# A change to a kernel

A Trainium2 kernel in raw Bass. Each change is traced through the code before it is run; then its result is given, and at the end why.

## The inputs

From the reference program:

~~~python
kernel_name = 'mk_cond_seq_d4_seqx_r4_28f910'
~~~

The reference program's inputs, by name, type and shape:

~~~text
x: float32 [64, 64, 512]
itok_B_1_2: int32 [64]
itok_B_17_1546: int32 [64]
_lenS: int32 [64]
L0_cond_W_down: float32 [3, 512, 256]
L0_cond_b_down: float32 [3, 256]
L0_cond_W_up: float32 [3, 256, 512]
L0_cond_b_up: float32 [3, 512]
L0_cond_gamma: float32 [3, 512]
L0_cond_beta: float32 [3, 512]
L1_cond_Wq: float32 [512, 512]
L1_cond_Wk: float32 [512, 512]
L1_cond_Wv: float32 [512, 512]
L1_cond_Wp: float32 [512, 512]
L1_cond_bp: float32 [512]
L1_cond_cW1: float32 [512, 2048]
L1_cond_cb1: float32 [2048]
L1_cond_cW2: float32 [2048, 512]
L1_cond_cb2: float32 [512]
L1_cond_mW1: float32 [1024, 2048]
L1_cond_mb1: float32 [2048]
L1_cond_mW2: float32 [2048, 512]
L1_cond_mb2: float32 [512]
L2_cond_W_down: float32 [3, 512, 256]
L2_cond_b_down: float32 [3, 256]
L2_cond_W_up: float32 [3, 256, 512]
L2_cond_b_up: float32 [3, 512]
L2_cond_gamma: float32 [3, 512]
L2_cond_beta: float32 [3, 512]
L3_cond_W_down: float32 [3, 512, 256]
L3_cond_b_down: float32 [3, 256]
L3_cond_W_up: float32 [3, 256, 512]
L3_cond_b_up: float32 [3, 512]
L3_cond_ln_w: float32 [3, 512]
L3_cond_ln_b: float32 [3, 512]
~~~

## The kernel

This version passes the check below. Parts that the changes do not touch are left out, as marked.

~~~python
from contextlib import ExitStack
import concourse.bass as bass
from concourse import mybir
F32 = mybir.dt.float32
F32R = mybir.dt.float32r
I32 = mybir.dt.int32
ALU = mybir.AluOpType
ACT = mybir.ActivationFunctionType
AX = mybir.AxisListType.X
P = 128
NSEQ = 64
LEN = 64
D = 512
KD = D // P
BN = 256
KB = BN // P
ROLES = 3
HID = 4 * D
CH = HID // D
GS = 8
NG = NSEQ // GS + ROLES - 1
SLOTS = NG * GS
GT = GS * LEN // P
# ... lines 24 to 26 left out
SBT = NSEQ * LEN // SB
TT = SBT // P
NH = SBT // 512
HT = TT // NH
XP = 4
# ... lines 32 to 35 left out
WROW = KD * BN + KB * D + KB
def product(pe, out, terms):
    last = None
    for i, ((lh, ll), (rh, rl)) in enumerate(terms):
        pe.matmul(out, lh, rh, start=(i == 0), stop=False)
        pe.matmul(out, lh, rl, start=False, stop=False)
        last = pe.matmul(out, ll, rh, start=False, stop=(i == len(terms) - 1))
    return last
def route(nc, consts, roles, codes, cb2):
    tab_src, tab_dst, tab_row, target_bias, ident = consts
    with ExitStack() as ctx:
        def sb(name, shape, dt=F32):
            return ctx.enter_context(nc.sbuf_tensor(name, shape, dt))
        def sem(name):
            return ctx.enter_context(nc.semaphore(name))
# ... lines 51 to 55 left out
        before = sb("before", [NSEQ, NSEQ])
# ... lines 57 to 60 left out
        place = sb("place", [NSEQ, ROLES])
# ... lines 62 to 79 left out
        ps_slot = ctx.enter_context(nc.psum_tensor("ps_slot", [P, 512], F32))
# ... lines 81 to 87 left out
        def _(sp):
            sp.dma_start(role_i[:], roles).then_inc(small_in, 16)
            sp.dma_start(codes_i[:], codes.broadcast_to([P, NSEQ])).then_inc(small_in, 16)
            sp.dma_start(cb2_sb[:], cb2).then_inc(small_in, 16)
        @block.gpsimd
        def _(pool):
            pool.memset(ident[:], 0.0).then_inc(made, 1)
# ... lines 95 to 114 left out
        def _(v):
            steps = [0]
            def step(ins):
                ins.then_inc(dve, 1)
                steps[0] += 1
                v.wait_ge(dve, steps[0])
# ... lines 121 to 131 left out
            step(v.tensor_scalar(up_r[:], up_i[:], -GS, None, ALU.bitwise_and))
            step(v.memset(base[:], 0.0))
            step(v.tensor_copy(base[:, 1:2], up_r[:, 0:1]))
            step(v.tensor_tensor(base[:, 2:3], base[:, 1:2], up_r[:, 1:2], ALU.add))
            step(v.tensor_tensor(place[:], base[:], ps_rank[:, 0:ROLES], ALU.add))
            step(v.tensor_tensor(placed[:], place[:], onehot[:], ALU.mult))
            step(v.reduce_sum(slot[:], placed[:], axis=AX))
            step(v.tensor_scalar(off_slot[:], iota_slot[:], -1.0, seq_off[:], ALU.mult, ALU.add))
            step(v.scalar_tensor_tensor(out=at_slot[:], in0=iota_slot[:], scalar=slot[:], in1=off_slot[:],
                                        op0=ALU.is_equal, op1=ALU.mult))
            step(v.tensor_copy(at_row[:], at_slot[:].rearrange("b (s a) -> b s a", a=1)
                               .broadcast_to([NSEQ, SLOTS, SROWS])))
            assert steps[0] == 19
            step(v.tensor_scalar(past1[:], iota_grp[:], base[0:1, 1:2], None, ALU.is_ge))
            step(v.tensor_scalar(past2[:], iota_grp[:], base[0:1, 2:3], None, ALU.is_ge))
            step(v.tensor_tensor(role_at[:], past1[:], past2[:], ALU.add))
            for layer in range(3):
                step(v.tensor_scalar(tab_row[:, layer * NG:(layer + 1) * NG], role_at[:],
                                     float(ROLES * layer), None, ALU.add))
            v.wait_ge(slots, 1)
            step(v.scalar_tensor_tensor(out=rows[:], in0=ps_slot[:, 0:NG], scalar=float(SROWS),
                                        in1=slot_rows[:], op0=ALU.mult, op1=ALU.add))
            step(v.tensor_copy(tab_dst[:, NG:2 * NG], rows[:]))
            for half in range(2):
                step(v.tensor_scalar(tab_src[:, half * NG:(half + 1) * NG], rows[:], float(NROWS - 1), None, ALU.min))
            step(v.tensor_copy(tab_dst[:, 0:NG], rows[:]))
        @block.tensor
        def _(pe):
            pe.wait_ge(made, 11)
            pe.wait_ge(dve, 3)
            pe.matmul(ps_rank[:, 0:ROLES], before[:], onehot[:], start=True, stop=True)
            pe.matmul(ps_rank[:, ROLES:2 * ROLES], ones[:], onehot[:], start=True, stop=True)\
                .then_inc(ranks, 1)
            pe.wait_ge(dve, 19)
            for n in range(NG):
                last = pe.matmul(ps_slot[:, n:n + 1], at_row[:, n * GS:(n + 1) * GS, :].rearrange("b s r -> b (s r)"),
                                 ones[:, 0:1], start=True, stop=True)
# ... lines 169 to 202 stand in the diff
        neg_mean = pair("neg_mean", [P, GT])
# ... lines 204 to 315 stand in the diff
                pe.wait_ge(fold_in[f], 32)
                for m in tiles:
# ... lines 318 to 543 stand in the diff
    w_raw = [w[:, 0:KD * D] for w in w_rows]
    NA, NBU, NC = 2 * CH + 1, 2 * CH + 1, CH
    TILES = KD * NH
    HTILES = 2 * CH * TILES
    with ExitStack() as ctx:
        place = [nc.sbuf_base]
        def sb(name, shape, dt=F32, at=None):
            size = 1
            for x in shape[1:]:
                size *= x
            if at is None:
                at = (place[0] + 31) // 32 * 32
                place[0] = at + 4 * size
                where[name] = at
            return nc.alloc_sbuf_tensor_at(name, shape, dt, offset=at)
        where = {}
        def sem(name):
            return ctx.enter_context(nc.semaphore(name))
        x_tok = sb("x_tok", [P, TT, D])
        base = x_tok[:].rearrange("p t n -> p (t n)")
        cms = base.rearrange("p (k n) -> p k n", k=KD)
        acc = sb("acc", [P, KD, SBT])
        xc_hi = sb("xc_hi", [P, KD, SBT], F32R)
        xc_lo = sb("xc_lo", [P, KD, SBT], F32R)
        o_hi = sb("o_hi", [P, KD, SBT], F32R, at=places["o_hi"])
        o_lo = sb("o_lo", [P, KD, SBT], F32R, at=places["o_lo"])
        h_hi = sb("h_hi", [P, KD, SBT], F32R)
        h_lo = sb("h_lo", [P, KD, SBT], F32R)
        a_hi = h_hi[:].rearrange("p k n -> p (k n)")[:, 0:KD * 512].rearrange("p (k n) -> p k n", k=KD)
        a_lo = h_lo[:].rearrange("p k n -> p (k n)")[:, 0:KD * 512].rearrange("p (k n) -> p k n", k=KD)
        yT = sb("yT", [P, KD, 512], at=where["h_hi"] + 4 * KD * 512)
        stage = sb("stage", [P, TT, D], at=where["h_lo"])
        w_hi = {s: sb(f"w_hi{s}", [P, KD, D], F32R) for s in "ABC"}
        w_lo = {s: sb(f"w_lo{s}", [P, KD, D], F32R, at=places["first_c"] if s == "C" else None) for s in "ABC"}
        g = [sb(f"g{i}", [P, 512]) for i in range(2)]
        probs = sb("probs", [P, HT, P])
        probsT = sb("probsT", [P, HT, P])
# ... lines 581 to 584 left out
        bias = sb("bias_cols", [P, 2 * HID // P + 2 * KD])
        cb1, mb1 = bias[:, 0:HID // P], bias[:, HID // P:2 * HID // P]
        bp, mb2 = bias[:, 2 * HID // P:2 * HID // P + KD], bias[:, 2 * HID // P + KD:]
        bank = [ctx.enter_context(nc.psum_tensor(f"bank{i}", [P, 512], F32)) for i in range(8)]
        x_in = [sem(f"x_in{i}") for i in range(XP)]
        bias_in = sem("bias_in")
        stored = [sem(f"stored{i}") for i in range(2)]
        hi_done = {s: sem(f"hi_done{s}") for s in "ABC"}
        lo_done = {s: sem(f"lo_done{s}") for s in "ABC"}
        tr_done = sem("tr_done")
        xraw_done = sem("xraw_done")
        xhi_done = sem("xhi_done")
        xlo_done = sem("xlo_done")
        y_mm = sem("y_mm")
        y_done = sem("y_done")
# ... lines 600 to 617 left out
        gelu_done = sem("gelu_done")
        hhi_done = sem("hhi_done")
        hlo_done = sem("hlo_done")
# ... lines 621 to 628 left out
        met = sem("met")
        def settled(eng):
            eng.sem_inc(met, 1)
# ... lines 632 to 635 left out
        def _(sp):
            def load_a(s, k, unit):
                sp.wait_ge(lo_done["A"], NA * s + k)
                sp.dma_start(w_raw[0], unit).then_inc(raw_in[0], 16)
            def load_bc(s, before_b, before_c, unit):
                sp.wait_ge(lo_done["B"], NBU * s + before_b)
                settled(sp)
                sp.wait_ge(lo_done["C"], NC * s + before_c)
                sp.dma_start(w_raw[1], unit).then_inc(raw_in[1], 16)
            def load_x(s):
                for i in range(XP):
                    sp.dma_start(x_tok[:, i * XT:(i + 1) * XT, :], src[bass.ds(s * SBT + i * XT * P, XT * P), :]
                                 .rearrange("(t p) n -> p t n", p=P)).then_inc(x_in[i], 16)
            sp.dma_start(bias[:], bias_cols).then_inc(bias_in, 16)
            load_x(0)
            for i, to in enumerate((fold_m, fold_v)):
                sp.wait_ge(raw_in[i], 16)
                sp.dma_start(to, w_raw[i]).then_inc(fold_stored, 16)
            sp.wait_ge(fold_stored, 32)
            def super_block(s, more):
# ... lines 656 to 660 left out
                for c in range(CH):
# ... lines 662 to 664 left out
                    if more and c == 0:
                        sp.wait_ge(sum_ready, TILES * s + TILES)
                        load_x(s + 1)
                for t in range(TT):
                    sp.wait_ge(fin_done, TT * s + TT + t + 1)
                    sp.dma_start(dst[bass.ds(s * SBT + t * P, P), :], stage[:, t, :]).then_inc(stored[t % 2], 16)
                for i in range(2):
                    sp.wait_ge(stored[i], 8 * TT * s + 8 * TT)
# ... lines 673 to 677 left out
        def _(pe):
# ... lines 679 to 682 left out
            def super_block(s):
                for t in range(TT):
                    if t % XT == 0:
                        pe.wait_ge(x_in[t // XT], 16 * s + 16)
                    pe.wait_ge(fin_done, TT * s + t + 1)
                    for k in range(KD):
                        last = pe.transpose(bank[t][:, k * P:(k + 1) * P], x_tok[:, t, k * P:(k + 1) * P], ident[:])
                    last.then_inc(tr_done, 1)
                def query(n):
                    pe.wait_ge(xlo_done, TT * s + HT * (n + 1))
                    for m in range(KD):
                        product(pe, bank[m][:], unit_terms("A", m, xc_hi, xc_lo, n)).then_inc(y_mm, 1)
                def scores(n):
                    pe.wait_ge(y_done, TILES * s + KD * (n + 1))
                    if n == 0:
                        pe.wait_ge(xlo_done, TT * s + HT + 1)
                    for i in range(HT):
                        t = HT * n + i
                        for k in range(KD):
                            last = pe.matmul(bank[4 + n][:, i * P:(i + 1) * P], yT[:, k, i * P:(i + 1) * P],
                                             acc[:, k, t * P:(t + 1) * P], start=(k == 0), stop=(k == KD - 1))
                    last.then_inc(s_mm, 1)
                def turn_probs(n):
                    pe.wait_ge(probs_done, 2 * NH * s + 2 * (n + 1))
                    for i in range(HT):
                        last = pe.transpose(bank[6 + n][:, i * P:(i + 1) * P], probs[:, i, :], ident[:])
                    last.then_inc(pt_mm, 1)
                def attend(n):
                    pe.wait_ge(pt_done, NH * s + n + 1)
                    for i in range(HT):
                        for k in range(KD):
                            last = pe.matmul(bank[i][:, k * P:(k + 1) * P], x_tok[:, HT * n + i, k * P:(k + 1) * P],
                                             probsT[:, i, :], start=True, stop=True)
                        last.then_inc(av_mm, 1)
# ... lines 717 to 737 left out
                def hidden(c, q, units):
                    n, j = q % NH, q // NH
                    if q >= 4:
                        pe.wait_ge(gelu_done, HTILES * s + TILES * c + q - 3)
                    product(pe, bank[q % 4][:], units(j, n)).then_inc(hid_mm, 1)
                def out_tiles(c, slot_b):
                    pe.wait_ge(lo_done["B"], slot_b)
                    for n in range(NH):
                        pe.wait_ge(hlo_done, HTILES * s + TILES * c + TILES - NH + 1 + n)
                        for m in range(KD):
# ... lines 748 to 750 left out
                            product(pe, bank[4 + r % 4][:], unit_terms("B", m, h_hi, h_lo, n)).then_inc(out_mm, 1)
# ... lines 752 to 758 left out
                with pe.Fori(0, CH) as c:
# ... lines 760 to 767 left out
                    for q in range(4):
# ... lines 769 to 771 left out
                        for i, ((lh, ll), (rh, rl)) in enumerate(unit_terms("C", j, xc_hi, xc_lo, n)):
                            pe.matmul(bank[q][:], lh, rh, start=False, stop=False)
                            pe.matmul(bank[q][:], lh, rl, start=False, stop=False)
                            last = pe.matmul(bank[q][:], ll, rh, start=False, stop=(i == KD - 1))
                        last.then_inc(hid_mm, 1)
# ... lines 777 to 780 left out
                for t in range(TT):
                    if t % HT == 0:
                        pe.wait_ge(acc_done, HTILES * (s + 1) - TILES + KD * (t // HT + 1))
                    for m in range(KD):
                        last = pe.transpose(bank[t][:, m * P:(m + 1) * P], acc[:, m, t * P:(t + 1) * P], ident[:])
                    last.then_inc(fin_mm, 1)
# ... lines 787 to 789 left out
        def _(act):
            def split(slot, n_raw, raw=None):
                i = 0 if slot == "A" else 1
                act.wait_ge(raw_in[i], 16 * n_raw)
                act.activation(w_hi[slot][:].rearrange("p k n -> p (k n)"), w_raw[i] if raw is None else raw, ACT.Copy).then_inc(hi_done[slot], 1)
            def super_block(s):
                nb = (NBU + NC) * s
                for t in range(TT):
                    act.wait_ge(tr_done, TT * s + t + 1)
                    tile = bank[t][:].rearrange("p (k t) -> p k t", k=KD)
                    act.activation(acc[:, :, t * P:(t + 1) * P], tile, ACT.Copy).then_inc(xraw_done, 1)
                    act.activation(xc_hi[:, :, t * P:(t + 1) * P], tile, ACT.Copy).then_inc(xhi_done, 1)
                def query(n):
                    for m in range(KD):
                        act.wait_ge(y_mm, TILES * s + KD * n + m + 1)
                        act.activation(yT[:, m, :], bank[m][:], ACT.Copy).then_inc(y_done, 1)
# ... lines 806 to 808 left out
                def turned(n):
# ... lines 810 to 816 left out
                def output(n):
                    for m in range(KD):
                        act.wait_ge(o_mm, TILES * s + KD * n + m + 1)
                        act.activation(o_hi[:, m, cols(n)], bank[4 + 2 * (m % 2)][:], ACT.Identity,
                                       bias=bp[:, m:m + 1]).then_inc(ohi_done, 1)
# ... lines 822 to 833 left out
                def chunk(c, bias_at):
                    for q in range(TILES):
                        n, j = q % NH, q // NH
                        at = HTILES * s + TILES * c + q + 1
# ... lines 838 to 841 left out
                        act.activation(g[q % 2][:], bank[q % 4][:], ACT.Gelu,
                                       bias=bias_at(j)).then_inc(gelu_done, 1)
# ... lines 844 to 867 left out
        def _(v):
# ... lines 869 to 873 left out
            def super_block(s):
# ... lines 875 to 878 left out
                def softmax(n):
                    v.wait_ge(s_mm, NH * s + n + 1)
                    at = NH * s + n
# ... lines 882 to 901 left out
                def attended(n):
                    for i in range(HT):
                        v.wait_ge(ahi_done, TT * s + HT * n + i + 1)
                        cs = slice(i * P, (i + 1) * P)
# ... lines 906 to 921 left out
                def hidden_lo(c):
                    for q in range(TILES):
                        n, j = q % NH, q // NH
                        v.wait_ge(hhi_done, HTILES * s + TILES * c + q + 1)
                        v.tensor_tensor(h_lo[:, j, cols(n)], g[q % 2][:], h_hi[:, j, cols(n)].bitcast(F32),
                                        ALU.subtract).then_inc(hlo_done, 1)
# ... lines 928 to 968 left out
        def _(pool):
# ... lines 970 to 985 left out
def build(nc, x, roles, codes, cb2, wqT, wkT, wvT, wp, w_packed, rows_packed,
          units_a, units_b, units_c, bias_cols, out):
    def scratch(name, shape):
        return nc.dram_tensor(name, shape, F32, kind="Internal").ap()
# ... lines 990 to 993 left out
    mid = scratch("mid", (3 * NG * P, GT * D))
    with ExitStack() as ctx:
        def sb(name, shape, dt=F32):
            return ctx.enter_context(nc.sbuf_tensor(name, shape, dt))
        consts = (sb("tab_src", [P, 2 * NG], I32), sb("tab_dst", [P, 2 * NG], I32), sb("tab_row", [1, 3 * NG], I32),
                  sb("target_bias", [P, KD, NSEQ]), sb("ident", [P, P]))
        route(nc, consts, roles, codes, cb2)
        w_raw = [sb(f"w_raw{i}", [P, WROW]) for i in range(2)]
        place = (nc.sbuf_base + 31) // 32 * 32
# ... lines 1003 to 1006 left out
        raw_in = [ctx.enter_context(nc.semaphore(f"raw_in{i}")) for i in range(2)]
        fold_in = [ctx.enter_context(nc.semaphore(f"fold_in{i}")) for i in range(2)]
# ... lines 1009 to 1033 left out
    w_packed = np.concatenate([packed_linear(w_down), packed_linear(w_up),
                               np.stack([column_tiles(b) for b in b_down])], axis=-1)
# ... lines 1036 to 1061 left out
~~~

## The check

Each version is built for the chip and then run in the instruction-level simulator with its race detector on. The run must end, and the outputs must be finite and agree with the reference within bounds. A version can fail by a data race, a semaphore race, a deadlock, NaN or inf, wrong values, a read of memory that it has not written, or a refusal by the build. The simulator fills memory that was never written with NaN and refuses most reads of bytes that still belong to an earlier tile.

## Change 1, to the kernel above

~~~diff
--- before.py
+++ after.py
@@ -169,34 +169,43 @@
             last.then_inc(slots, 1)
 def ffn_layers(nc, tag, consts, layers, src, mid, dst, w_packed, rows_packed, w_raw, fold=None):
     tab_src, tab_dst, tab_row, _, ident = consts
-    NJ = NG * len(layers)
+    NL = len(layers)
+    NJ = NG * NL
+    NX = NG if NL > 1 else 6
+    NB = ROLES * NL
+    HALF = GT // 2
     with ExitStack() as ctx:
-        def sb(name, shape, dt=F32):
-            return ctx.enter_context(nc.sbuf_tensor(f"{tag}_{name}", shape, dt))
+        spare = nc.sbuf_base - 4 * (5 * KD * D + 8)
+        place = [(nc.sbuf_base + 127) // 128 * 128]
+        def sb(name, shape, dt=F32, at=None):
+            size = 1
+            for n in shape[1:]:
+                size *= n
+            if at is None:
+                at = (place[0] + 127) // 128 * 128
+                place[0] = at + 4 * size
+            return nc.alloc_sbuf_tensor_at(f"{tag}_{name}", shape, dt, offset=at)
         def pair(name, shape, dt=F32):
             return [sb(f"{name}{u}", shape, dt) for u in range(2)]
         def sem(name):
             return ctx.enter_context(nc.semaphore(f"{tag}_{name}"))
-        src_row = pair("src_row", [P, 1], I32)
-        dst_row = pair("dst_row", [P, 1], I32)
-        row_ready = sem("row_ready")
-        out_row_ready = sem("out_row_ready")
-        x_tok = pair("x_tok", [P, GT, D])
-        x_bias = pair("x_bias", [P, GT, D])
+        IN_SPARE = 5 if NL > 1 else 0
+        x = [sb(f"x{i}", [P, GT, D], at=spare + 4 * GT * D * i if i < IN_SPARE else None) for i in range(NX)]
         xT_hi = sb("xT_hi", [P, KD, 512], F32R)
         xT_lo = sb("xT_lo", [P, KD, 512], F32R)
         wd_hi = pair("wd_hi", [P, KD, BN], F32R)
         wd_lo = pair("wd_lo", [P, KD, BN], F32R)
         wu_hi = pair("wu_hi", [P, KB, D], F32R)
         wu_lo = pair("wu_lo", [P, KB, D], F32R)
-        bias_down = pair("bias_down", [P, KB])
-        bias_up = pair("bias_up", [P, D])
-        gain = pair("gain", [P, 2, D])
-        g = pair("g", [P, 512])
         h_hi = pair("h_hi", [P, KB, 512], F32R)
         h_lo = pair("h_lo", [P, KB, 512], F32R)
-        y = pair("y", [P, GT, D])
-        normed = pair("normed", [P, GT, D])
+        gain = pair("gain", [P, 2, D])
+        up_rows = sb("up_rows", [P, NB * D], F32R)
+        raw_rows = sb("raw_rows", [P, NB * D])
+        pick = sb("pick", [P, P], F32R)
+        src_row = [sb(f"src_row{g}", [P, 1], I32) for g in range(NG)]
+        dst_row = [sb(f"dst_row{g}", [P, 1], I32) for g in range(NG)]
+        bias_down = pair("bias_down", [P, KB])
         stats = sb("stats", [P, GT, 6])
         mean_var = sb("mean_var", [P, GT, 2])
         var_eps = pair("var_eps", [P, GT])
@@ -204,112 +213,125 @@
         power = sb("power", [P, GT])
         rstd = pair("rstd", [P, GT])
         shift = pair("shift", [P, GT])
-        bank = [ctx.enter_context(nc.psum_tensor(f"{tag}_bank{i}", [P, 512], F32)) for i in range(8)]
-        bank_T, bank_D, bank_U = bank[0:4], bank[4:6], bank[6:8]
+        turned = [ctx.enter_context(nc.psum_tensor(f"{tag}_turned{i}", [P, HALF, KD * P], F32)) for i in range(2)]
+        bank_D = [ctx.enter_context(nc.psum_tensor(f"{tag}_down{i}", [P, 512], F32)) for i in range(KB)]
+        bank_U = [ctx.enter_context(nc.psum_tensor(f"{tag}_up{i}", [P, 512], F32)) for i in range(2)]
         x_in = [sem(f"x_in{u}") for u in range(2)]
+        stored = [sem(f"stored{u}") for u in range(2)]
         w_in = [sem(f"w_in{u}") for u in range(2)]
-        bup_in = [sem(f"bup_in{u}") for u in range(2)]
         gain_in = [sem(f"gain_in{u}") for u in range(2)]
-        stored = [sem(f"stored{u}") for u in range(2)]
+        rows_in = sem("rows_in")
+        pick_made = sem("pick_made")
+        rows_zeroed = sem("rows_zeroed")
+        rows_hi = sem("rows_hi")
+        rows_lo = sem("rows_lo")
+        row_ready = sem("row_ready")
+        out_row_ready = sem("out_row_ready")
+        const_ready = sem("const_ready")
         tr_done = sem("tr_done")
-        down_done = sem("down_done")
-        up_done = sem("up_done")
         xhi_done = sem("xhi_done")
         xlo_done = sem("xlo_done")
+        wdhi_done = sem("wdhi_done")
+        wdlo_done = sem("wdlo_done")
+        wuhi_done = sem("wuhi_done")
+        wulo_done = sem("wulo_done")
+        down_done = sem("down_done")
         gelu_done = sem("gelu_done")
         hhi_done = sem("hhi_done")
         hlo_done = sem("hlo_done")
-        wdhi_done = sem("wdhi_done")
-        wuhi_done = sem("wuhi_done")
-        wdlo_done = sem("wdlo_done")
-        wulo_done = sem("wulo_done")
-        xb_done = sem("xb_done")
+        up_done = sem("up_done")
         y_done = sem("y_done")
         bn_done = sem("bn_done")
         aggr_done = sem("aggr_done")
-        met = sem("met")
-        const_ready = sem("const_ready")
         moments_done = sem("moments_done")
         rstd_done = sem("rstd_done")
         norm_done = sem("norm_done")
         mul_done = sem("mul_done")
         add_done = sem("add_done")
+        last_mul = sem("last_mul")
+        last_add = sem("last_add")
         fold_mm = sem("fold_mm")
-        def steps(eng, step):
-            for j in range(4):
-                step(j, j // 2, j % 2)
-            with eng.Fori(2, NJ // 2 - 1) as h:
-                step(2 * h, h, 0)
-                step(2 * h + 1, h, 1)
-            step(NJ - 2, NJ // 2 - 1, 0)
-            step(NJ - 1, NJ // 2 - 1, 1)
-        def is_int(j, *values):
-            return isinstance(j, int) and j in values
-        def settled(eng):
-            eng.sem_inc(met, 1)
         block = ctx.enter_context(nc.Block())
         @block.sync
         def _(sp):
             def row_of(j):
-                return sp.value_load(tab_row[0:1, bass.ds(j + NG * layers[0], 1)], min_val=0, max_val=3 * ROLES - 1)
-            def load(j, h, u):
-                row = row_of(j)
-                sp.dma_start(w_raw[u][:], w_packed[bass.ds(row, 1)].rearrange("a p n -> (a p) n")).then_inc(w_in[u], 16)
-                sp.dma_start(bias_up[u][:], rows_packed[bass.ds(row, 1), 0, :].broadcast_to([P, D])).then_inc(bup_in[u], 16)
-            def load_gain(j, h, u):
-                sp.dma_start(gain[u][:].rearrange("p a n -> p (a n)"),
+                at = layers[j // NG] * NG + j % NG
+                return sp.value_load(tab_row[0:1, at:at + 1], min_val=0, max_val=3 * ROLES - 1)
+            def load_weights(j):
+                if j >= 2:
+                    sp.wait_ge(wdhi_done, 2 * (j - 2) + 2)
+                    sp.wait_ge(wdlo_done, j - 1)
+                    sp.wait_ge(wulo_done, j - 1)
+                sp.dma_start(w_raw[j % 2][:], w_packed[bass.ds(row_of(j), 1)].rearrange("a p n -> (a p) n"))\
+                  .then_inc(w_in[j % 2], 16)
+            def load_gain(j):
+                if j >= 2:
+                    sp.wait_ge(add_done, 2 * (j - 2) + 2)
+                sp.dma_start(gain[j % 2][:].rearrange("p a n -> p (a n)"),
                              rows_packed[bass.ds(row_of(j), 1), 1:3, :].rearrange("r a n -> r (a n)").broadcast_to([P, 2 * D]))\
-                  .then_inc(gain_in[u], 16)
-            load(0, 0, 0)
-            load(1, 0, 1)
-            ahead_steps = (1, 2, 3, NJ - 2, NJ - 1)
-            def step(j, h, u):
-                if not is_int(j, NJ - 2, NJ - 1):
-                    sp.wait_ge(xb_done, j + 1)
-                    sp.wait_ge(wdlo_done, j + 1)
-                    sp.wait_ge(wdhi_done, 2 * j + 2)
-                    sp.wait_ge(wulo_done, j + 1)
-                    settled(sp)
-                    load(j + 2, h + 1, u)
-                if not is_int(j, 0, 1):
-                    sp.wait_ge(add_done, GT * j - GT)
-                    settled(sp)
-                load_gain(j, h, u)
-                if fold and is_int(j, *ahead_steps):
-                    to, of, loaded = fold[0][ahead_steps.index(j)]
+                  .then_inc(gain_in[j % 2], 16)
+            load_weights(0)
+            sp.wait_ge(rows_zeroed, 1)
+            for p in (0, 32):
+                sp.dma_start(raw_rows[p:p + 1, :].rearrange("p (r n) -> p r n", r=NB),
+                             rows_packed[layers[0] * ROLES:layers[0] * ROLES + NB, 0:1, :].rearrange("r a n -> a r n"))\
+                  .then_inc(rows_in, 16)
+            load_weights(1)
+            ahead = (1, 2, 3, NJ - 2, NJ - 1)
+            for j in range(NJ):
+                if j + 2 < NJ:
+                    load_weights(j + 2)
+                load_gain(j)
+                if fold and j in ahead:
+                    to, of, loaded = fold[0][ahead.index(j)]
                     sp.dma_start(to, of).then_inc(loaded, 16)
-            steps(sp, step)
         @block.tensor
         def _(pe):
-            def transposes(j, h, u):
-                pe.wait_ge(x_in[u], 16 * (h + 1))
+            def transposes(j):
+                if j < NG:
+                    pe.wait_ge(x_in[j % 2], 16 * (j // 2 + 1))
+                else:
+                    pe.wait_ge(add_done, 2 * (j - NG) + 2)
+                if j:
+                    pe.wait_ge(xlo_done, 2 * j)
                 for t in range(GT):
-                    if not is_int(j, 0):
-                        pe.wait_ge(xlo_done, GT * j - GT + t + 1)
                     for k in range(KD):
-                        last = pe.transpose(bank_T[t][:, k * P:(k + 1) * P],
-                                            x_tok[u][:, t, k * P:(k + 1) * P], ident[:])
-                    last.then_inc(tr_done, 1)
-            def down(j, h, u):
-                pe.wait_ge(xlo_done, GT * j + GT)
+                        last = pe.transpose(turned[t // HALF][:, t % HALF, k * P:(k + 1) * P],
+                                            x[j % NX][:, t, k * P:(k + 1) * P], ident[:])
+                    if t % HALF == HALF - 1:
+                        last.then_inc(tr_done, 1)
+            def down(j):
+                u = j % 2
+                pe.wait_ge(xlo_done, 2 * j + 2)
                 pe.wait_ge(wdlo_done, j + 1)
                 for m in range(KB):
-                    if not is_int(j, 0):
-                        pe.wait_ge(gelu_done, KB * j - KB + m + 1)
+                    if j:
+                        pe.wait_ge(hlo_done, KB * (j - 1) + m + 1)
                     ms = slice(m * P, (m + 1) * P)
                     product(pe, bank_D[m][:], [((wd_hi[u][:, k, ms], wd_lo[u][:, k, ms]),
                                                 (xT_hi[:, k, :], xT_lo[:, k, :])) for k in range(KD)])\
                         .then_inc(down_done, 1)
-            def up(j, h, u):
+            def up(j):
+                u = j % 2
+                at = layers[j // NG] * NG + j % NG
+                row = pe.value_load(tab_row[0:1, at:at + 1], min_val=layers[0] * ROLES, max_val=layers[0] * ROLES + NB - 1)
+                own = up_rows[:, bass.ds(row * D - layers[0] * ROLES * D, D)]
                 pe.wait_ge(hlo_done, KB * j + KB)
                 pe.wait_ge(wulo_done, j + 1)
+                if j == 0:
+                    pe.wait_ge(rows_lo, 1)
+                    pe.wait_ge(pick_made, 2)
                 for t in range(GT):
-                    if not (is_int(j, 0) and t < 2):
+                    if j or t >= 2:
                         pe.wait_ge(y_done, GT * j + t - 1)
                     ts = slice(t * P, (t + 1) * P)
-                    product(pe, bank_U[t % 2][:], [((h_hi[u][:, k, ts], h_lo[u][:, k, ts]),
-                                                    (wu_hi[u][:, k, :], wu_lo[u][:, k, :])) for k in range(KB)])\
-                        .then_inc(up_done, 1)
+                    pe.matmul(bank_U[t % 2][:], pick[:], own, start=True, stop=False)
+                    for k in range(KB):
+                        pe.matmul(bank_U[t % 2][:], h_hi[u][:, k, ts], wu_hi[u][:, k, :], start=False, stop=False)
+                        pe.matmul(bank_U[t % 2][:], h_hi[u][:, k, ts], wu_lo[u][:, k, :], start=False, stop=False)
+                        last = pe.matmul(bank_U[t % 2][:], h_lo[u][:, k, ts], wu_hi[u][:, k, :],
+                                         start=False, stop=(k == KB - 1))
+                    last.then_inc(up_done, 1)
             def fold_tiles(f, tiles):
                 _, pairs, fold_in, raw_in = fold
                 left, right = pairs[f]
@@ -318,226 +340,230 @@
                     if f:
                         pe.wait_ge(raw_in[0], 16 // KD * (m + 1))
                     for k in range(KD):
-                        last = pe.matmul(bank_T[m][:], left[:, k * D + m * P:k * D + (m + 1) * P],
+                        last = pe.matmul(turned[m // HALF][:, m % HALF, :], left[:, k * D + m * P:k * D + (m + 1) * P],
                                          right[:, k * D:(k + 1) * D], start=(k == 0), stop=(k == KD - 1))
                     last.then_inc(fold_mm, 1)
-            transposes(0, 0, 0)
-            def step(j, h, u):
-                down(j, h, u)
-                if not is_int(j, NJ - 1):
-                    transposes(j + 1, h + u, 1 - u)
+            transposes(0)
+            for j in range(NJ):
+                down(j)
+                if j + 1 < NJ:
+                    transposes(j + 1)
                 elif fold:
                     fold_tiles(0, range(KD // 2))
-                if not is_int(j, 0):
-                    up(j - 1, h - 1 + u, 1 - u)
-                if fold and is_int(j, NJ - 1):
+                if j:
+                    up(j - 1)
+                if fold and j == NJ - 1:
                     fold_tiles(0, range(KD // 2, KD))
-            steps(pe, step)
-            up(NJ - 1, NJ // 2 - 1, 1)
+            up(NJ - 1)
             if fold:
                 fold_tiles(1, range(KD))
         @block.scalar
         def _(act):
-            def split_down(j, h, u):
-                act.wait_ge(w_in[u], 16 * (h + 1))
+            def split_down(j):
+                u = j % 2
+                act.wait_ge(w_in[u], 16 * (j // 2 + 1))
+                if j >= 2:
+                    act.wait_ge(down_done, KB * (j - 2) + KB)
                 act.activation(wd_hi[u][:].rearrange("p k n -> p (k n)"), w_raw[u][:, 0:KD * BN], ACT.Copy).then_inc(wdhi_done, 1)
                 act.activation(bias_down[u][:], w_raw[u][:, KD * BN + KB * D:WROW], ACT.Copy).then_inc(wdhi_done, 1)
-            def split_up(j, h, u):
-                if not is_int(j, 0, 1):
-                    act.wait_ge(up_done, GT * j - GT)
+            def split_up(j):
+                u = j % 2
+                if j >= 2:
+                    act.wait_ge(up_done, GT * (j - 2) + GT)
                 act.activation(wu_hi[u][:].rearrange("p k n -> p (k n)"),
                                w_raw[u][:, KD * BN:KD * BN + KB * D], ACT.Copy).then_inc(wuhi_done, 1)
-            def transposed_hi(j, h, u):
-                for t in range(GT):
-                    act.wait_ge(tr_done, GT * j + t + 1)
-                    act.activation(xT_hi[:, :, t * P:(t + 1) * P],
-                                   bank_T[t][:].rearrange("p (k t) -> p k t", k=KD), ACT.Copy).then_inc(xhi_done, 1)
-            def gelu(j, h, u):
+            def transposed_hi(j):
+                for i in range(2):
+                    act.wait_ge(tr_done, 2 * j + i + 1)
+                    cs = slice(i * HALF * P, (i + 1) * HALF * P)
+                    act.activation(xT_hi[:, :, cs].rearrange("p k (i t) -> p i k t", i=HALF),
+                                   turned[i][:].rearrange("p i (k t) -> p i k t", k=KD), ACT.Copy).then_inc(xhi_done, 1)
+            def gelu(j):
                 act.wait_ge(wdhi_done, 2 * j + 2)
                 for m in range(KB):
                     act.wait_ge(down_done, KB * j + m + 1)
-                    if not is_int(j, 0):
-                        act.wait_ge(hlo_done, KB * j - KB + m + 1)
-                    act.activation(g[m][:], bank_D[m][:], ACT.Gelu, bias=bias_down[u][:, m:m + 1]).then_inc(gelu_done, 1)
+                    act.activation(bank_D[m][:], bank_D[m][:], ACT.Gelu, bias=bias_down[j % 2][:, m:m + 1]).then_inc(gelu_done, 1)
                     act.wait_ge(gelu_done, KB * j + m + 1)
-                    act.activation(h_hi[u][:, m, :], g[m][:], ACT.Copy).then_inc(hhi_done, 1)
-            def norm(j, h, u):
+                    act.activation(h_hi[j % 2][:, m, :], bank_D[m][:], ACT.Copy).then_inc(hhi_done, 1)
+            def norm(j):
                 act.wait_ge(rstd_done, 2 * j + 2)
                 for t in range(GT):
-                    act.activation(y[u][:, t, :], y[u][:, t, :], ACT.Identity,
-                                   scale=rstd[u][:, t:t + 1], bias=shift[u][:, t:t + 1]).then_inc(norm_done, 1)
+                    act.activation(x[j % NX][:, t, :], x[j % NX][:, t, :], ACT.Identity,
+                                   scale=rstd[j % 2][:, t:t + 1], bias=shift[j % 2][:, t:t + 1]).then_inc(norm_done, 1)
             def folded(f):
                 for m in range(KD):
                     act.wait_ge(fold_mm, KD * f + m + 1)
-                    act.activation(w_raw[f][:, m * D:(m + 1) * D], bank_T[m][:], ACT.Copy).then_inc(fold[3][f], 16 // KD)
-            split_down(0, 0, 0)
-            transposed_hi(0, 0, 0)
-            def step(j, h, u):
-                split_up(j, h, u)
-                gelu(j, h, u)
-                if not is_int(j, NJ - 1):
-                    split_down(j + 1, h + u, 1 - u)
-                    transposed_hi(j + 1, h + u, 1 - u)
-                if not is_int(j, 0, 1):
-                    norm(j - 2, h - 1, u)
-            steps(act, step)
-            norm(NJ - 2, NJ // 2 - 1, 0)
+                    act.activation(w_raw[f][:, m * D:(m + 1) * D], turned[m // HALF][:, m % HALF, :], ACT.Copy)\
+                       .then_inc(fold[3][f], 16 // KD)
+            split_down(0)
+            act.wait_ge(rows_in, 32)
+            act.wait_ge(rows_zeroed, 2)
+            act.activation(up_rows[0:64, :], raw_rows[0:64, :], ACT.Copy).then_inc(rows_hi, 1)
+            transposed_hi(0)
+            for j in range(NJ):
+                split_up(j)
+                gelu(j)
+                if j + 1 < NJ:
+                    split_down(j + 1)
+                    transposed_hi(j + 1)
+                if j >= 2:
+                    norm(j - 2)
+            norm(NJ - 2)
             if fold:
                 act.wait_ge(wdlo_done, NJ)
                 act.wait_ge(wulo_done, NJ)
                 folded(0)
-            norm(NJ - 1, NJ // 2 - 1, 1)
+            norm(NJ - 1)
             if fold:
                 folded(1)
         @block.vector
         def _(v):
-            def split_down(j, h, u):
+            def split_down(j):
+                u = j % 2
                 v.wait_ge(wdhi_done, 2 * j + 1)
                 v.tensor_tensor(wd_lo[u][:].rearrange("p k n -> p (k n)"), w_raw[u][:, 0:KD * BN],
                                 wd_hi[u][:].bitcast(F32).rearrange("p k n -> p (k n)"), ALU.subtract).then_inc(wdlo_done, 1)
-            def split_up(j, h, u):
+            def split_up(j):
+                u = j % 2
                 v.wait_ge(wuhi_done, j + 1)
                 v.tensor_tensor(wu_lo[u][:].rearrange("p k n -> p (k n)"), w_raw[u][:, KD * BN:KD * BN + KB * D],
-                                   wu_hi[u][:].bitcast(F32).rearrange("p k n -> p (k n)"), ALU.subtract).then_inc(wulo_done, 1)
-            def transposed_lo(j, h, u, t):
-                v.wait_ge(xhi_done, GT * j + t + 1)
-                v.tensor_tensor(xT_lo[:, :, t * P:(t + 1) * P], bank_T[t][:].rearrange("p (k t) -> p k t", k=KD),
-                                xT_hi[:, :, t * P:(t + 1) * P].bitcast(F32), ALU.subtract).then_inc(xlo_done, 1)
-            def hidden_lo(j, h, u, m):
+                                wu_hi[u][:].bitcast(F32).rearrange("p k n -> p (k n)"), ALU.subtract).then_inc(wulo_done, 1)
+            def transposed_lo(j, i):
+                v.wait_ge(xhi_done, 2 * j + i + 1)
+                cs = slice(i * HALF * P, (i + 1) * HALF * P)
+                v.tensor_tensor(xT_lo[:, :, cs].rearrange("p k (i t) -> p i k t", i=HALF),
+                                turned[i][:].rearrange("p i (k t) -> p i k t", k=KD),
+                                xT_hi[:, :, cs].bitcast(F32).rearrange("p k (i t) -> p i k t", i=HALF),
+                                ALU.subtract).then_inc(xlo_done, 1)
+            def hidden_lo(j, m):
                 v.wait_ge(hhi_done, KB * j + m + 1)
-                v.tensor_tensor(h_lo[u][:, m, :], g[m][:], h_hi[u][:, m, :].bitcast(F32), ALU.subtract).then_inc(hlo_done, 1)
-            def shift_gain(j, h, u, t):
-                v.wait_ge(mul_done, GT * j + t + 1)
-                v.tensor_tensor(normed[u][:, t, :], normed[u][:, t, :], gain[u][:, 1, :], ALU.add).then_inc(add_done, 1)
-            def residual(j, h, u, t):
-                if t == 0:
-                    v.wait_ge(xb_done, j + 1)
-                    if not is_int(j, 0, 1):
-                        v.wait_ge(mul_done, GT * j - GT)
+                v.tensor_tensor(h_lo[j % 2][:, m, :], bank_D[m][:], h_hi[j % 2][:, m, :].bitcast(F32),
+                                ALU.subtract).then_inc(hlo_done, 1)
+            def residual(j, t):
                 v.wait_ge(up_done, GT * j + t + 1)
-                v.tensor_tensor(y[u][:, t, :], bank_U[t % 2][:], x_bias[u][:, t, :], ALU.add).then_inc(y_done, 1)
-            def statistics(j, h, u, t):
+                v.tensor_tensor(x[j % NX][:, t, :], bank_U[t % 2][:], x[j % NX][:, t, :], ALU.add).then_inc(y_done, 1)
+            def statistics(j, t):
                 v.wait_ge(y_done, GT * j + t + 1)
-                v.bn_stats(stats[:, t, :], y[u][:, t, :]).then_inc(bn_done, 1)
-            def aggregate(j, h, u):
-                v.wait_ge(bn_done, GT * j + GT)
-                settled(v)
+                v.bn_stats(stats[:, t, :], x[j % NX][:, t, :]).then_inc(bn_done, 1)
+            def aggregate(j):
+                u = j % 2
                 for t in range(GT):
+                    v.wait_ge(bn_done, GT * j + t + 1)
                     v.bn_aggr(mean_var[:, t, :], stats[:, t, :]).then_inc(aggr_done, 1)
-                if not is_int(j, 0, 1):
-                    v.wait_ge(rstd_done, 2 * j - 2)
+                if j >= 2:
+                    v.wait_ge(rstd_done, 2 * (j - 2) + 2)
                 v.wait_ge(aggr_done, GT * j + GT)
                 v.tensor_scalar(var_eps[u][:], mean_var[:, :, 1], LN_EPS, None, ALU.add).then_inc(moments_done, 1)
                 v.tensor_scalar(neg_mean[u][:], mean_var[:, :, 0], -1.0, None, ALU.mult).then_inc(moments_done, 1)
-            split_down(0, 0, 0)
+            split_down(0)
+            v.wait_ge(rows_hi, 1)
+            v.tensor_tensor(up_rows[32:33, :], raw_rows[32:33, :], up_rows[32:33, :].bitcast(F32), ALU.subtract)\
+             .then_inc(rows_lo, 1)
+            for i in range(2):
+                transposed_lo(0, i)
+            for j in range(NJ):
+                split_up(j)
+                hidden_lo(j, 0)
+                if j + 1 < NJ:
+                    split_down(j + 1)
+                hidden_lo(j, 1)
+                if j + 1 < NJ:
+                    transposed_lo(j + 1, 0)
+                if j:
+                    residual(j - 1, 0)
+                if j + 1 < NJ:
+                    transposed_lo(j + 1, 1)
+                if j:
+                    residual(j - 1, 1)
+                    statistics(j - 1, 0)
+                    residual(j - 1, 2)
+                    statistics(j - 1, 1)
+                    residual(j - 1, 3)
+                    statistics(j - 1, 2)
+                    statistics(j - 1, 3)
+                    aggregate(j - 1)
+            j = NJ - 1
             for t in range(GT):
-                transposed_lo(0, 0, 0, t)
-            def step(j, h, u):
-                hidden_lo(j, h, u, 0)
-                split_up(j, h, u)
-                hidden_lo(j, h, u, 1)
-                if not is_int(j, NJ - 1):
-                    split_down(j + 1, h + u, 1 - u)
-                for t in range(GT):
-                    if not is_int(j, NJ - 1):
-                        transposed_lo(j + 1, h + u, 1 - u, t)
-                    if not is_int(j, 0) and 1 <= t <= 2:
-                        residual(j - 1, h - 1 + u, 1 - u, t - 1)
-                for t in range(GT):
-                    if not is_int(j, 0):
-                        statistics(j - 1, h - 1 + u, 1 - u, t)
-                        if t < GT - 2:
-                            residual(j - 1, h - 1 + u, 1 - u, t + 2)
-                    if not is_int(j, 0, 1):
-                        shift_gain(j - 2, h - 1, u, t)
-                if not is_int(j, 0):
-                    aggregate(j - 1, h - 1 + u, 1 - u)
-            steps(v, step)
+                residual(j, t)
+                statistics(j, t)
+            aggregate(j)
+            v.wait_ge(gain_in[j % 2], 16 * (j // 2 + 1))
             for t in range(GT):
-                residual(NJ - 1, NJ // 2 - 1, 1, t)
-                shift_gain(NJ - 2, NJ // 2 - 1, 0, t)
-                statistics(NJ - 1, NJ // 2 - 1, 1, t)
-            aggregate(NJ - 1, NJ // 2 - 1, 1)
-            for t in range(GT):
-                shift_gain(NJ - 1, NJ // 2 - 1, 1, t)
+                v.wait_ge(norm_done, GT * j + t + 1)
+                v.tensor_tensor(x[j % NX][:, t, :], x[j % NX][:, t, :], gain[j % 2][:, 0, :], ALU.mult).then_inc(last_mul, 1)
+                if t:
+                    v.wait_ge(last_mul, t)
+                    v.tensor_tensor(x[j % NX][:, t - 1, :], x[j % NX][:, t - 1, :], gain[j % 2][:, 1, :], ALU.add).then_inc(last_add, 1)
+            v.wait_ge(last_mul, GT)
+            v.tensor_tensor(x[j % NX][:, GT - 1, :], x[j % NX][:, GT - 1, :], gain[j % 2][:, 1, :], ALU.add).then_inc(last_add, 1)
         @block.gpsimd
         def _(pool):
-            def add_bias(j, h, u):
-                pool.wait_ge(x_in[u], 16 * (h + 1))
-                pool.wait_ge(bup_in[u], 16 * (h + 1))
-                if not is_int(j, 0, 1):
-                    pool.wait_ge(y_done, GT * j - GT)
-                pool.tensor_tensor(x_bias[u][:], x_tok[u][:],
-                                   bias_up[u][:].rearrange("p (a n) -> p a n", a=1).broadcast_to([P, GT, D]),
-                                   ALU.add).then_inc(xb_done, 1)
-            def rstd_shift(j, h, u):
-                pool.wait_ge(const_ready, 1)
+            def rstd_shift(j):
+                u = j % 2
                 pool.wait_ge(moments_done, 2 * j + 2)
                 pool.tensor_tensor(rstd[u][:], var_eps[u][:], power[:], ALU.pow).then_inc(rstd_done, 1)
                 pool.wait_ge(rstd_done, 2 * j + 1)
                 pool.tensor_tensor(shift[u][:], neg_mean[u][:], rstd[u][:], ALU.mult).then_inc(rstd_done, 1)
-            def multiply_gain(j, h, u):
-                pool.wait_ge(gain_in[u], 16 * (h + 1))
-                if not is_int(j, 0, 1):
-                    pool.wait_ge(stored[u], 16 * h)
-                for t in range(GT):
-                    pool.wait_ge(norm_done, GT * j + t + 1)
-                    pool.tensor_tensor(normed[u][:, t, :], y[u][:, t, :], gain[u][:, 0, :], ALU.mult).then_inc(mul_done, 1)
-            def either(j, first, second):
-                if len(layers) == 1:
-                    first()
-                elif isinstance(j, int):
-                    (first if j < NG else second)()
+            def gain_shift(j):
+                u = j % 2
+                pool.wait_ge(gain_in[u], 16 * (j // 2 + 1))
+                for i in range(2):
+                    ts = slice(i * HALF, (i + 1) * HALF)
+                    pool.wait_ge(norm_done, GT * j + (i + 1) * HALF)
+                    pool.tensor_tensor(x[j % NX][:, ts, :], x[j % NX][:, ts, :],
+                                       gain[u][:, 0:1, :].broadcast_to([P, HALF, D]), ALU.mult).then_inc(mul_done, 1)
+                for i in range(2):
+                    ts = slice(i * HALF, (i + 1) * HALF)
+                    pool.wait_ge(mul_done, 2 * j + i + 1)
+                    pool.tensor_tensor(x[j % NX][:, ts, :], x[j % NX][:, ts, :],
+                                       gain[u][:, 1:2, :].broadcast_to([P, HALF, D]), ALU.add).then_inc(add_done, 1)
+            def gather(j):
+                pool.tensor_copy(src_row[j][:], tab_src[:, j:j + 1]).then_inc(row_ready, 1)
+                if j >= 2:
+                    pool.wait_ge(tr_done, 2 * (j - 2) + 2)
+                if j >= NX:
+                    pool.wait_ge(stored[j % 2], 16 * ((j - NX) // 2 + 1))
+                pool.wait_ge(row_ready, j + 1)
+                pool.indirect_dma_start(out=x[j % NX][:].rearrange("p t n -> p (t n)"), out_offset=None, in_=src,
+                                        in_offset=bass.IndirectOffsetOnAxis(ap=src_row[j][:], axis=0))\
+                    .then_inc(x_in[j % 2], 16)
+            def scatter(j):
+                g = j % NG
+                pool.tensor_copy(dst_row[g][:], tab_dst[:, NG + g:NG + g + 1]).then_inc(out_row_ready, 1)
+                if j == NJ - 1:
+                    pool.wait_ge(last_add, GT)
                 else:
-                    with pool.If(j < NG):
-                        first()
-                    with pool.Else():
-                        second()
-            def gather(j, h, u):
-                pool.tensor_copy(src_row[u][:], tab_src[:, bass.ds(j, 1)]).then_inc(row_ready, 1)
-                pool.wait_ge(row_ready, j + 1)
-                settled(pool)
-                to = x_tok[u][:].rearrange("p t n -> p (t n)")
-                def sequences():
-                    pool.indirect_dma_start(out=to, out_offset=None, in_=src,
-                                            in_offset=bass.IndirectOffsetOnAxis(ap=src_row[u][:], axis=0)).then_inc(x_in[u], 16)
-                def first_layers():
-                    pool.dma_start(to, mid[bass.ds(j * P, P), :]).then_inc(x_in[u], 16)
-                either(j, sequences, first_layers)
-            def scatter(j, h, u):
-                pool.wait_ge(add_done, GT * j + GT)
-                pool.tensor_copy(dst_row[u][:], tab_dst[:, bass.ds(j + NG * (2 - len(layers)), 1)]).then_inc(out_row_ready, 1)
-                pool.wait_ge(out_row_ready, j + 1)
-                settled(pool)
-                of = normed[u][:].rearrange("p t n -> p (t n)")
-                def first_layers():
-                    pool.dma_start(mid[bass.ds((j + NG) * P, P), :], of).then_inc(stored[u], 16)
-                def sequences():
-                    pool.indirect_dma_start(out=dst, out_offset=bass.IndirectOffsetOnAxis(ap=dst_row[u][:], axis=0),
-                                            in_=of, in_offset=None).then_inc(stored[u], 16)
-                either(j, first_layers if len(layers) > 1 else sequences, sequences)
+                    pool.wait_ge(add_done, 2 * j + 2)
+                pool.wait_ge(out_row_ready, g + 1)
+                pool.indirect_dma_start(out=dst, out_offset=bass.IndirectOffsetOnAxis(ap=dst_row[g][:], axis=0),
+                                        in_=x[j % NX][:].rearrange("p t n -> p (t n)"), in_offset=None)\
+                    .then_inc(stored[g % 2], 16)
+            pool.memset(raw_rows[:], 0.0).then_inc(rows_zeroed, 1)
+            pool.memset(up_rows[:].bitcast(F32), 0.0).then_inc(rows_zeroed, 1)
+            pool.wait_ge(rows_zeroed, 2)
+            gather(0)
+            gather(1)
             pool.memset(power[:], -0.5).then_inc(const_ready, 1)
-            gather(0, 0, 0)
-            gather(1, 0, 1)
-            def step(j, h, u):
-                add_bias(j, h, u)
-                if not is_int(j, NJ - 2, NJ - 1):
-                    pool.wait_ge(tr_done, GT * j + GT)
-                    pool.wait_ge(xb_done, j + 1)
-                    gather(j + 2, h + 1, u)
-                if not is_int(j, 0, 1):
-                    multiply_gain(j - 2, h - 1, u)
-                    scatter(j - 2, h - 1, u)
-                if not is_int(j, 0):
-                    rstd_shift(j - 1, h - 1 + u, 1 - u)
-            steps(pool, step)
-            multiply_gain(NJ - 2, NJ // 2 - 1, 0)
-            scatter(NJ - 2, NJ // 2 - 1, 0)
-            rstd_shift(NJ - 1, NJ // 2 - 1, 1)
-            multiply_gain(NJ - 1, NJ // 2 - 1, 1)
-            scatter(NJ - 1, NJ // 2 - 1, 1)
+            pool.memset(pick[:].bitcast(F32), 0.0).then_inc(const_ready, 1)
+            pool.wait_ge(const_ready, 2)
+            for i, p in enumerate((0, 32)):
+                pool.memset(pick[p:p + 1, :].bitcast(F32), 1.0).then_inc(pick_made, 1)
+                pool.wait_ge(pick_made, i + 1)
+            for j in range(NJ):
+                if j + 2 < NG:
+                    gather(j + 2)
+                if j >= 2:
+                    rstd_shift(j - 2)
+                    gain_shift(j - 2)
+                    if j - 2 >= NJ - NG:
+                        scatter(j - 2)
+            rstd_shift(NJ - 2)
+            gain_shift(NJ - 2)
+            scatter(NJ - 2)
+            rstd_shift(NJ - 1)
+            scatter(NJ - 1)
             for u in range(2):
-                pool.wait_ge(stored[u], 16 * (NJ // 2))
+                pool.wait_ge(stored[u], 16 * (NG // 2))
 def core_layer(nc, consts, early, units_a, units_b, units_c, fold_m, fold_v, bias_cols, src, dst):
     _, _, _, target_bias, ident = consts
     w_rows, first_c, places, raw_in = early
~~~

### Trace

1. Hunks in order.
- Hunk 1: `sb` now places by offset; `x_tok`, `x_bias`, `y`, `normed` become one ring `x[0..NX-1]`, five of them at `spare` when `NL > 1`. `g` and `bias_up` go; `up_rows` (F32R), `raw_rows`, `pick` (F32R) and per-group `src_row`/`dst_row` arrive.
- Hunk 2: `bank_T` becomes `turned[0..1]`, two banks each; new semaphores `rows_*`, `pick_made`, `last_*`; loops unrolled; SP loads and PE `transposes`, `down`, `up` rewritten, the bias entering by a `pick` matmul.
- Hunk 3: fold goes to `turned`; Gelu in place in `bank_D`; residual, norm and gain in place in `x`; `mid` is dropped; Pool order changes.

2. Numbers: `NG` = 10, `GT` = 4, `HALF` = 2, `KB` = 2, `KD` = 4. With two layers `NJ` = 20, `NX` = 10, `NB` = 6; with one, `NJ` = 10, `NX` = 6, `NB` = 3. PSUM: 2+2+2+2 = 8 banks, which fits.

3. `spare`. It lies 4·(5·2048+8) = 40992 bytes below `sbuf_base`; five `x` tiles take 5·8192 = 40960. Two `w_raw` rows are 2·2050·4 = 16400 bytes, and 16400 + 3·8192 = 40976, plus padding about 40992. Does `spare` therefore cover `w_raw` itself? That holds if three 8 KiB buffers follow `w_raw`; five would put `spare` past it. The allocations stand in lines 1003 to 1006, which are left out, as do the `fold` targets loaded at j = 1, 2, 3, so this cannot be decided.

4. SBUF above `sbuf_base`, two layers: `x` 40, `xT` 16, `wd` 16, `wu` 16, `h` 16, `gain` 8, `up_rows` 12, `raw_rows` 12 KiB, about 140 KiB with small tiles. The old set held 64 KiB of `x_tok`, `x_bias`, `y`, `normed` plus 8 for `g` and `bias_up`; the new one holds 64.5 in their place. Space closes.

5. F32R producers. `up_rows` feeds an F32R matmul. Rows 0:64 are written by the ACT copy into F32R, row 32 by a DVE subtract into F32R, rows 64:128 by `pool.memset(up_rows[:].bitcast(F32), 0.0)`. `pick` is written only by memsets through `.bitcast(F32)`: 0.0 over the whole tile, then 1.0 at partitions 0 and 32. Every other F32R matmul operand in the kernel is written by an instruction whose output is F32R. Does the build accept a matmul operand declared F32R but produced as F32? The Trainium skill ("DMA: Bandwidth & Descriptors") treats a float32r destination as a cast from float32, so the two are distinct types; on producers by memset it does not say. This stays open as a build risk.

6. Bias value. `pick` has ones in rows 0 and 32, so the matmul gives `up_rows[0] + up_rows[32]` = hi + (raw − hi) on all 128 outputs. `start=True` on it, `start=False` after: one group per bank. `own` has offset `row*D - layers[0]*ROLES*D` within `NB*D`. It is a register-held offset on a PE moving operand, with one `value_load` for each of 20 steps; the Trainium skill does not say whether that is refused. Ordering: SP waits `rows_zeroed` 1, but both memsets increment it on Pool. Can the value 1 be met by the second memset? They are consecutive on one FIFO queue, and each core runs its share in order, so the `raw_rows` memset counts first. ACT waits `rows_in` 32 and `rows_zeroed` 2; PE waits `rows_lo` 1 and `pick_made` 2. Closed.

7. `w_raw` reload, j = 2: waits `wdhi_done` 2, `wdlo_done` 1, `wulo_done` 1; the last follows `wuhi_done` 1, covering the `wu_hi` read. `w_in[0]` reaches 32 only after ACT saw 16. ACT `split_up(j)` follows `split_down(j)`, which waited `w_in`. `wd_hi[u]` rewrite waits `down_done` for j−2; DVE's read of it precedes `down(j-2)` through `wdlo_done`. `bias_down[u]` was last read by `gelu(j-2)` on the same engine, whose completion was waited by `gelu_done`.

8. `xT_hi` rewrite by `transposed_hi(j+1)` waits `tr_done` 2j+3, incremented by transposes issued after `down(j)`; the Trainium skill ("PSUM — Partial Sum Buffer") states matmuls complete in program order, and ACT also waited `down_done` in `gelu(j)`. `turned` reuse waits `xlo_done` 2j, both halves. `bank_D[m]`: PE, ACT, ACT, DVE chained by `down_done`, `gelu_done`, `hhi_done`, and `hlo_done` back to PE. `h_hi[u]` rewrite in `gelu(j)`: `split_up(j)` just waited `up_done` for j−2. All closed.

9. `x` chain. `residual(j)` waits `up_done`, behind `transposes(j)` on PE. `norm(j)` waits `rstd_done` 2j+2, behind `moments_done`, `bn_done`, `y_done`. Second layer j = 10 waits `add_done` 2, group 0 complete in `x[0]`. One layer, `gather(6)`: waits `stored[0]` 16, from `scatter(0)`. Pool order: `gather(6)` is issued at j = 4, `scatter(0)` at j = 2. `gather(9)` at j = 7 waits `stored[1]` 32, from `scatter(3)` at j = 5. Fine.

10. Shared `stored[0]`: `scatter(2)` issues at j = 4 after `gather(6)` waited 16; `scatter(4)` at j = 6 after `gather(8)` waited 32. `scatter(6)`, `scatter(8)` have only the final wait of 80 behind them. `x_in[0]`: `gather(2)` waits `tr_done` 2, after PE saw 16. No ambiguous count.

11. `rstd[u]`, `shift[u]`, `var_eps[u]`. `rstd_shift(j)` overwrites what `norm(j-2)` read; Pool waited `norm_done` in `gain_shift(j-2)` earlier. `var_eps` waits `rstd_done` 2(j−2)+2. `power`: `const_ready` 2 waited once. `stats` rewritten by `statistics(j,0)` after `aggr_done` was fully waited. `mean_var` rewritten by `aggregate(j)` after the two `tensor_scalar` reads of j−1, same engine with many waited instructions between; this shape existed before and the intervening `y_done` waits follow those reads in the DVE's in-order queue.

12. Deadlock, j = 3. ACT `norm(1)` needs `rstd_shift(1)` at Pool j = 3, after `gather(5)` (needs `tr_done` 8, `transposes(3)`, issued at PE step 2) and `aggregate(1)` at DVE step 2. SP step 1: `load_weights(3)` needs `wulo_done` 2; step 2: `load_weights(4)` needs `wulo_done` 3, then `load_gain(2)` needs `add_done` 2, which needs `norm(0)` at ACT step 2's end, needing `split_down(3)`, already loaded. Step 3 likewise lags by one. Last: `load_gain(NJ-1)` waits `add_done` 2NJ−4, and the total is 2NJ−2. No cycle.

13. Fold. `fold_tiles(0, ...)` writes `turned[0]` after `down(NJ-1)` waited `xlo_done` 2NJ. ACT reads `turned[0][:,0,:]` while PE writes slot 1, a different bank. Fold 1 waits `raw_in[0]` per m. The fold loads at NJ−2 and NJ−1 follow only `load_gain`'s wait `add_done` for j−2; if `fold` comes with `NL > 1` and they land in `spare` (`x[0..4]`, groups 10 to 14), their scatters were issued but `stored` is waited by nobody on SP. Targets are unseen, so this is possible only.

14. Weighing. Every printed semaphore chain closes. Open points: the F32-written `pick` and `up_rows` used as F32R matmul operands and the register-offset PE operand, both decided at build, hence met first and on every schedule; the `spare` aliasing, which depends on unseen lines and would show only in the run. The forecast is a refusal by the build, with a race on `spare` second.

Verdict before the run: the build refuses it (chance of passing: 35 in 100).

### Result

The version passed the check. It also gave the right result on a Trainium2 chip.

## Why change 1 passed

A near version failed with a data race:

~~~text
RaceCondition: Single-core race (core 0)
WRITE(first_src_row0_199) without proper synchronization with prior op READ(first_src_row0_199) that updates first_x_in0 to 16, but this WRITE only waited on first_x_in0 >= 0.
Prior Instruction I-2234 :  PL DMACopy out=[dt.float32@first_x0_174_set:[[2048, 128], [1, 2048]]] in=[dt.float32@in_x_set:[[2048, 1024], [1, 2048]], dt.int32@first_src_row0_199_set:[[1, 128], [1, 1]], R[Pool_last_index_2232]] queue=qPoolDynamic mode=Copy oob_is_err=True cce_op=AluOpType.bypass single_packet=False ant_dge_precooked=False  update:S[first_x_in0]+=16
[cut]
~~~

From that version to this one (the hunks that bear on the fault; 4 others are left out):

~~~diff
--- before.py
+++ after.py
@@ -204,6 +204,6 @@
         raw_rows = sb("raw_rows", [P, NB * D])
         pick = sb("pick", [P, P], F32R)
-        src_row = pair("src_row", [P, 1], I32)
-        dst_row = pair("dst_row", [P, 1], I32)
+        src_row = [sb(f"src_row{g}", [P, 1], I32) for g in range(NG)]
+        dst_row = [sb(f"dst_row{g}", [P, 1], I32) for g in range(NG)]
         bias_down = pair("bias_down", [P, KB])
         stats = sb("stats", [P, GT, 6])
@@ -519,14 +519,16 @@
                                        gain[u][:, 1:2, :].broadcast_to([P, HALF, D]), ALU.add).then_inc(add_done, 1)
             def gather(j):
-                pool.tensor_copy(src_row[j % 2][:], tab_src[:, j:j + 1]).then_inc(row_ready, 1)
+                pool.tensor_copy(src_row[j][:], tab_src[:, j:j + 1]).then_inc(row_ready, 1)
+                if j >= 2:
+                    pool.wait_ge(tr_done, 2 * (j - 2) + 2)
                 if j >= NX:
-                    pool.wait_ge(stored[j % NX], 16 * (j // NX))
+                    pool.wait_ge(stored[j % 2], 16 * ((j - NX) // 2 + 1))
                 pool.wait_ge(row_ready, j + 1)
                 pool.indirect_dma_start(out=x[j % NX][:].rearrange("p t n -> p (t n)"), out_offset=None, in_=src,
-                                        in_offset=bass.IndirectOffsetOnAxis(ap=src_row[j % 2][:], axis=0))\
-                    .then_inc(x_in[j % NX], 16)
+                                        in_offset=bass.IndirectOffsetOnAxis(ap=src_row[j][:], axis=0))\
+                    .then_inc(x_in[j % 2], 16)
             def scatter(j):
                 g = j % NG
-                pool.tensor_copy(dst_row[g % 2][:], tab_dst[:, NG + g:NG + g + 1]).then_inc(out_row_ready, 1)
+                pool.tensor_copy(dst_row[g][:], tab_dst[:, NG + g:NG + g + 1]).then_inc(out_row_ready, 1)
                 if j == NJ - 1:
                     pool.wait_ge(last_add, GT)
~~~

The easiest place to break is the index tile that each indirect DMA reads. By the message's rule, that read lasts until the DMA's semaphore reaches 16, so issuing the DMA on Pool does not free the tile.

The near version had `src_row = pair(...)` and opened `gather` with `pool.tensor_copy(src_row[j % 2][:], ...)`, with no wait in front of it. The message names a write to `first_src_row0_199` that waited only on `first_x_in0 >= 0`, against gather `I-2234`, which reads it and raises `first_x_in0` by 16. The writer is cut from the message; it is likely the copy in `gather(2)`.

This version has `src_row = [sb(f"src_row{g}", ...) for g in range(NG)]`. `gather(j)` runs for j = 0 to 9, so each tile is written once, and `pool.wait_ge(row_ready, j + 1)` orders that write before its read. The new `pool.wait_ge(tr_done, 2 * (j - 2) + 2)` stands after the copy, so it does not guard the tile; it keeps one gather in flight per `x_in` semaphore. `dst_row[g]` is likewise written once (a paired `dst_row` alone: not run).

The old kernel also paired `src_row`. There `pool.wait_ge(tr_done, GT * j + GT)` preceded `gather(j + 2, ...)`, behind PE's wait on `x_in[u]`.

The trace in hindsight. Step 14 turned two open points into the verdict: "The forecast is a refusal by the build". Steps 5 and 6 had said of them that the skill "does not say". Step 5 leaned on the float32r sentence of the Trainium skill's "DMA: Bandwidth & Descriptors", which concerns casts during a DMA. Its "Every other F32R matmul operand" also covered writers that are left out. No printed line broke a stated rule and the traced chains closed, which pointed to a pass. The build accepted `pick`, `up_rows` and `own`.

No step visited the index tiles after step 1 listed "per-group `src_row`/`dst_row`", yet step 14 said "Every printed semaphore chain closes". `src_row[j]` over `range(NG)` showed one write per tile. The race on `spare` that was ranked second did not appear in the run. The counts in steps 2 to 4 and 9 to 12 recount correctly.

To carry over. When a change rewrites the waits around indirect DMAs, check that each index tile is either written once or rewritten only behind a wait that follows the earlier DMA's full completion count, or an explicit drain on Pool, placed before the copy. An operand form that the trace leaves undecided is an open point, not grounds to forecast a refusal.
